# A change to a kernel

A Trainium2 kernel in raw Bass. Each change is traced through the code before it is run; then its result is given, and at the end why.

## The inputs

From the reference program:

~~~python
kernel_name = 'mk_early_fusion_embed_d1_tok_img256_r4_73974f'
~~~

The reference program's inputs, by name, type and shape:

~~~text
x: float32 [64, 64, 64, 3]
x_txt: int32 [64, 77]
L0_tok_fc0_w: float32 [3, 32]
L0_tok_fc0_b: float32 [32]
L0_tok_ln0_g: float32 [32]
L0_tok_ln0_b: float32 [32]
L0_tok_w1r: float32 [4, 32, 32, 12, 12]
L0_tok_w1i: float32 [4, 32, 32, 12, 12]
L0_tok_w2r: float32 [4, 32, 32, 12, 12]
L0_tok_w2i: float32 [4, 32, 32, 12, 12]
L0_tok_conv_w: float32 [4, 32, 32]
L0_tok_conv_b: float32 [4, 32]
L0_tok_ln_g: float32 [4, 32]
L0_tok_ln_b: float32 [4, 32]
L0_tok_fc1_w: float32 [32, 128]
L0_tok_fc1_b: float32 [128]
L0_tok_fc2_w: float32 [128, 64]
L0_tok_fc2_b: float32 [64]
L0_tok_fc3_w: float32 [64, 1]
L0_tok_fc3_b: float32 [1]
L0_txt_token_emb: float32 [8000, 64]
L0_txt_instr_emb: float32 [1024, 64]
L0_txt_arg_emb: float32 [1024, 64]
L0_txt_gamma: float32 [64]
L0_txt_beta: float32 [64]
L0_attn_W_qkv: float32 [192, 64]
L0_attn_W_proj: float32 [64, 64]
L0_attn_b_proj: float32 [64]
L0_attn_temperature: float32 [1]
L0_ffn_route_id: int32 [64]
L0_ffn_Wi: float32 [128, 64]
L0_ffn_bi: float32 [128]
L0_ffn_Wr: float32 [2, 16, 128, 128]
L0_ffn_br: float32 [2, 16, 128]
L0_ffn_Ws: float32 [2, 1, 128, 128]
L0_ffn_bs: float32 [2, 1, 128]
L0_ffn_Wo: float32 [64, 128]
L0_ffn_bo: float32 [64]
~~~

## The kernel

This version passes the check below. Parts that the changes do not touch are left out, as marked.

~~~python
import numpy as np
import concourse.bass as bass
from concourse import mybir
from contextlib import ExitStack, nullcontext
F32 = mybir.dt.float32
I32 = mybir.dt.int32
ALU = mybir.AluOpType
ACT = mybir.ActivationFunctionType
AX = mybir.AxisListType
IMGS, Y, X, C = 64, 64, 64, 32
PAIRS = IMGS // 2
KX, KYH = 12, 12
KY = 2 * KYH
MODES = KYH * KX
LAYERS = 4
CH = C // 2
STEM = 0
# ... lines 18 to 26 left out
def at_least(eng, sem, value):
    if isinstance(value, int) and value <= 0:
        return
    eng.wait_ge(sem, value)
def waits_apart(eng, passed):
    eng.sem_inc(passed, 1)
def couple(step, i, per, pairs=2):
# ... lines 34 to 36 left out
def each_step(eng, step, drain, per):
    couple(step, 0, per)
    couple(step, 1, per)
    with eng.Fori(2, COUPLES - 1) as i:
        couple(step, i, per)
    couple(step, COUPLES - 1, per)
    couple(step, COUPLES, per, drain)
def behind(i, p, j, lag, per):
    n, j = divmod(per * p + j - lag, per)
    i, p = i + n // 2, n % 2
    if isinstance(i, int) and not 0 <= i < COUPLES:
        return None
    return i, p, j
def token_network(nc, t, tokens):
    with ExitStack() as ctx:
        def sb(name, shape, dt=F32):
            return ctx.enter_context(nc.sbuf_tensor(name, shape, dt))
        def sem(name):
            return ctx.enter_context(nc.semaphore(name))
# ... lines 56 to 72 left out
        sums, root, inv, step = ([sb(f"{n}{h}", [128, 2, 16]) for h in range(2)] for n in ("sums", "root", "inv", "step"))
# ... lines 74 to 133 left out
        ps = ctx.enter_context(nc.psum_tensor("ps", [128, 8, 512], F32))
        def is_last(s):
            return isinstance(s, int) and s == LAYERS
        def main_ps(s, h, u):
            return ps[:, u if is_last(s) else 2 * h + u, :]
        def quad_ps(h):
            return ps[:, 0, 128 * h:128 * h + 128]
        def channel_ps(q):
            return ps[:, 1 + q, 0:256]
        t_mid, t_last = ps[:, 4, :], ps[:, 2, :]
        z_mid, z_last = [ps[:, 5 + c, :] for c in range(2)], [ps[:, 6 + c, 0:128] for c in range(2)]
        x_ps = ps[:, 6, 0:2 * MODES]
        a_ps = ps[:, 7, 0:8 * TRIG * 2]
        hx_ps = ps[:, 5, 0:256]
        xs_ps = ps[:, 6:8, 0:MODES]
        ax_ps, xk_ps = ps[:, 7, MODES:MODES + XCH * TRIG * 2], ps[:, 7, 512 - MODES:512]
        f1_ps, f2_ps, f3_ps = ps[:, 4:8, :], ps[:, 4:6, :], ps[:, 3, :]
# ... lines 151 to 185 left out
        x_ready = sem("x_ready")
# ... lines 187 to 223 left out
        def where(i, p, h, lag):
            c = behind(i, p, h, lag, 2)
            return c and (2 * c[0] + c[1], c[2])
# ... lines 227 to 254 left out
        def _(sp):
# ... lines 256 to 289 left out
            def stem_step(i, p, h):
                g = 2 * i + p
                if behind(i, p, h, 0, 2):
                    if p == 0 and h == 0:
                        load_w(0, i)
                    if h == 1 and (nxt := behind(i, p, 0, -4, 2)):
# ... lines 296 to 298 left out
                if h == 0 and not (isinstance(i, int) and g == 0) and behind(i, p, h, 0, 2) and (nxt := behind(i, p, h, -2, 2)):
# ... lines 300 to 302 left out
                if c := where(i, p, h, 3):
                    store_h(0, *c)
            each_step(sp, stem_step, 2, 2)
# ... lines 306 to 322 left out
            def layer_pass(s):
                between(s, False)
                def step(i, p, h):
                    g = 2 * i + p
                    if p == 0 and h == 0 and behind(i, p, h, 0, 2):
                        load_w(s, i)
                    if nxt := where(i, p, h, -2):
# ... lines 330 to 332 left out
                    if h == 1 and behind(i, p, h, 0, 2) and (nxt := where(i, p, 0, -4)):
# ... lines 334 to 336 left out
                    if h == 0:
                        for lag in (3, 2):
                            if c := where(i, p, h, lag):
                                store_h(s, *c)
                each_step(sp, step, 2, 2)
            def last_pass(s):
                between(s, True)
                def step(i, p, h):
                    g = 2 * i + p
                    if behind(i, p, h, 0, 2) and (nxt := where(i, p, h, -4)):
# ... lines 347 to 353 left out
                    if h == 0 and (c := behind(i, p, 1, 4, 2)):
# ... lines 355 to 370 left out
                each_step(sp, step, 2, 2)
# ... lines 372 to 378 left out
        def _(pe):
            pe.wait_ge(const_in, NCONST)
            pe.wait_ge(consts_ready, CONSTS)
            def keep_awake(bank, columns, count):
                for _ in range(count):
                    if columns > 128:
                        moving = ident[:].unsqueeze(1).to_broadcast([128, columns // 128, 128])
                    else:
                        moving = ident[:, 0:columns]
                    nc.tensor.matmul(bank[:, 0:columns], ident[:], moving, start=True, stop=True)
# ... lines 389 to 434 left out
            def i1(s, g, first, end):
                if first == 0:
                    pe.wait_ge(gt_ready, rank(s, g) - PAIRS + 1)
                    pe.wait_ge(x_ready, PAIRS * s if isinstance(g, int) and g < 3 else rank(s, g) - 2)
# ... lines 439 to 462 left out
                pe.wait_ge(norm_ready, n + 2)
                pe.wait_ge(hc_ready, n + k)
                for a in range(4):
                    src = zt[h][:].rearrange("p u (n r) -> p (u n) r", r=8)[:, :, 2 * a + k]
                    last = nc.tensor.transpose(t_last[:, 128 * a:128 * a + 128], src, ident[:])
                last.then_inc(t_ready, 1)
            def f1(s, b, g, j):
                if j == 0:
                    pe.wait_ge(hp_ready, 4 * rank(s, g) + 4)
                pe.wait_ge(a_ready, 4 * rank(s, g) + j)
                for k in range(8):
                    for a in range(2):
                        for u in range(2):
                            row = 64 * a + 32 * u
                            last = nc.tensor.matmul(a_ps[row:row + 32, 2 * TRIG * k:2 * TRIG * k + 2 * TRIG],
                                                    hp[b][:, u, 8 * j + k].rearrange("p v r -> p (v r)"),
                                                    d1[:, a].rearrange("p x s -> p (x s)"),
                                                    start=True, stop=True, tile_position=(0, row))
                last.then_inc(a_psr, 1)
            def f2(s, b, g, m):
                if m == 0:
                    pe.wait_ge(a_ready, 4 * rank(s, g) + 4)
                    at_least(pe, x_ready, rank(s, g))
                for a in range(6):
                    for c in range(2):
                        o = KY * (6 * m + a)
                        last = nc.tensor.matmul(x_ps[64 * c:64 * c + 64, o:o + KY],
                                                asb[b][:, KX * m + 2 * a + c].rearrange("y c s -> y (c s)"),
                                                cy[:], start=True, stop=True, tile_position=(0, 64 * c))
                if m == 1:
                    last.then_inc(x_psr, 1)
            def turn_x(b, g, h):
                pe.wait_ge(norm_ready, 4 * g + 2 * h + 2)
                at_least(pe, hx_ready, 2 * g + h)
                for r in range(8):
                    q, a = divmod(r, 2)
                    last = nc.tensor.matmul(hx_ps[32 * q:32 * q + 16, 128 * a:128 * a + 128],
                                            hx[b].rearrange("p u k v r -> p (u k v) r")[:, :, 8 * h + r], ident[:],
                                            start=True, stop=True, tile_position=(0, 32 * q))
                last.then_inc(hx_psr, 1)
            def channels_out(g, h):
                pe.wait_ge(hx_ready, 2 * g + h + 1)
                at_least(pe, hc_ready, 4 * g + 2 * h)
                for q in range(4):
                    k = slice(32 * q, 32 * q + 32)
                    last = nc.tensor.matmul(channel_ps(q), f0x[k, 0, :], hxT[h][k], start=True, stop=True, tile_position=(32 * q, 0))
                    if q % 2:
                        last.then_inc(t_ready, 1)
            def f1_x(b, g):
                pe.wait_ge(norm_ready, 4 * g + 4)
                at_least(pe, xk_ready, g)
                for k in range(XCH):
                    for a in range(2):
                        for u in range(2):
                            row = 64 * a + 32 * u
                            last = nc.tensor.matmul(ax_ps[row:row + 32, 2 * TRIG * k:2 * TRIG * k + 2 * TRIG],
                                                    hx[b][:, u, k].rearrange("p v r -> p (v r)"),
                                                    d1[:, a].rearrange("p x s -> p (x s)"),
                                                    start=True, stop=True, tile_position=(0, row))
                last.then_inc(a_psr, 1)
            def f2_x(g):
                pe.wait_ge(a_ready, g + 1)
                at_least(pe, x_ready, g)
                for a in range(6):
                    for m in range(2):
                        for c in range(2):
                            row = 64 * m + 32 * c
                            last = nc.tensor.matmul(xk_ps[row:row + 2 * XCH, KY * a:KY * a + KY],
                                                    asx[:, KX * m + 2 * a + c].rearrange("y k s -> y (k s)"),
                                                    cy[:], start=True, stop=True, tile_position=(0, row))
                last.then_inc(xk_psr, 1)
            def modes_out(g):
                pe.wait_ge(xk_ready, g + 1)
                at_least(pe, x_ready, g)
                pe.wait_ge(a_ready, min(g + 2, PAIRS) if isinstance(g, int) else g + 2)
                for m in range(2):
                    k = slice(64 * m, 64 * m + 32 + 2 * XCH)
                    last = nc.tensor.matmul(xs_ps[:, m, :], f0x[k, 1, :], xk[k], start=True, stop=True, tile_position=(64 * m, 0))
                last.then_inc(x_psr, 1)
            def stem():
# ... lines 543 to 552 stand in the diff
                        f1_x(c[1], 2 * c[0] + c[1])
                    if c := behind(i, p, h, 2, 2):
# ... lines 555 to 563 stand in the diff
                    return nullcontext() if isinstance(g, int) else pe.If(g >= 2)
                def where_next(g):
                    return nullcontext() if isinstance(g, int) else pe.If(g < PAIRS - 1)
                def step(g):
                    edge = isinstance(g, int)
                    here = not edge or g < PAIRS
                    old, older = not edge or 1 <= g <= PAIRS, not edge or g >= 2
                    if here:
                        conv(s, 0, g, 0)
                    drain = edge and g == PAIRS
                    if older:
                        with where_older(g):
                            turn(s, 0, g - 2, 1, 1)
                            f2(s, 0, g - 2, 0)
                    if drain:
                        keep_awake(z_mid[0], 256, 1)
                    if old:
                        turn(s, 0, g - 1, 0, 0)
                    if older:
                        with where_older(g):
                            f2(s, 0, g - 2, 1)
                    if drain:
                        keep_awake(z_mid[0], 256, 1)
                    if old:
                        turn(s, 0, g - 1, 0, 1)
                    if drain:
                        keep_awake(z_mid[0], 512, 1)
                    if here:
                        widen(s, 0, g, 1)
                    if old:
                        f1(s, 0, g - 1, 0)
                    if here:
                        conv(s, 0, g, 1)
                    for j, piece in enumerate(((0, 6), (6, 11), (11, 16))):
                        if here:
                            with where_next(g):
                                i1(s, g + 1, *piece)
                        if drain:
                            keep_awake(z_mid[0], 128, 2)
                        if old and j == 2:
                            turn(s, 0, g - 1, 1, 0)
                        if old:
                            f1(s, 0, g - 1, j + 1)
                    if edge and g == 0:
                        keep_awake(ps[:, 7, :], 512, 3)
                    if edge and g == PAIRS + 1:
                        keep_awake(z_mid[0], 256, 1)
                    if not edge or g < PAIRS - 1:
                        with where_next(g):
                            widen(s, 0, g + 1, 0)
                widen(s, 0, 0, 0)
                step(0)
                with pe.Fori(1, PAIRS) as g:
                    step(g)
                step(PAIRS)
                step(PAIRS + 1)
            def mix(s):
                before = KY // 2 * (s - 1)
                pe.wait_ge(x_ready, PAIRS * s)
                pe.wait_ge(w_cent, COUPLES * s)
                pe.wait_ge(hc_ready, 4 * PAIRS * s)
                waits_apart(pe, passed)
                for e in range(KY // 2):
                    if e >= 4:
                        for b in range(2):
                            pe.wait_ge(gs_ready[b], before + e - 3)
                        waits_apart(pe, passed)
                    for a in range(6):
                        for j in range(2):
                            for b in range(2):
                                k, mode = slice(64 * b, 64 * b + 64), KY * a + 2 * e + j
                                last = nc.tensor.matmul(
                                    ps[64 * j:64 * j + 64, 2 * (e % 4) + b, 64 * a:64 * a + 64],
                                    xsb[k, mode, :], wsb[k, mode].rearrange("k s c -> k (s c)"),
                                    start=True, stop=True, tile_position=(64 * b, 64 * j))
                    last.then_inc(mix_ready, 1)
                pe.wait_ge(gs_ready[0], before + KY // 2 - 3)
                waits_apart(pe, passed)
                keep_awake(ps[:, 0, :], 512, 6)
                for b in range(2):
# ... lines 644 to 678 left out
            def last_pass(s):
                def step(i, p, h):
                    g = 2 * i + p
                    heads, c, nxt = where(i, p, h, 2), where(i, p, h, 1), where(i, p, h, -2)
                    for k in range(2):
                        if heads:
                            fc1_rows(*heads, k)
                        if k == 0 and behind(i, p, h, 0, 2):
                            widen(s, p, g, h)
                            conv(s, p, g, h)
                        if k == 1 and (d := where(i, p, h, 3)):
# ... lines 690 to 696 left out
                each_step(pe, step, 2, 2)
# ... lines 698 to 706 left out
                for e in range(2):
                    i1_last(0, 0, h, e)
            pe.wait_ge(zl_ready, 8)
            last_pass(LAYERS)
        @block.scalar
        def _(act):
            act.wait_ge(const_in, NCONST)
            act.wait_ge(consts_ready, CONSTS)
            def square(s, g, h, u):
                q = 2 * rank(s, g) + h
                act.wait_ge(main_ready, q + 1)
                at_least(act, var_ready, 2 * q + u - 1)
                if is_last(s):
                    dst = sql[u][:, :, 0:C, :].rearrange("p v c r -> p v (c r)")
                else:
                    dst = sq[u][:, 0:C, :].rearrange("p (v c) n -> p v (c n)", v=2)
                nc.scalar.activation(dst, main_ps(s, h, u).rearrange("p (v n) -> p v n", v=2), ACT.Square
                                     ).then_inc(sq_ready, 1)
            def gelu(s, g, h, u):
                if u == 0 and h == 0:
                    act.wait_ge(a_psr, 4 * rank(s, g))
                if u == 0 and h == 1:
                    act.wait_ge(t_ready, 4 * rank(s, g))
                act.wait_ge(zt_ready, 4 * (rank(s, g) - PAIRS) + 2 * h + u + 1)
                nc.scalar.activation(hp_unit(0, h, u), zt[h][:, u].rearrange("p (n r) -> p n r", r=8), ACT.Gelu
                                     ).then_inc(hp_ready, 1)
            def hc_copy(s, g, h, k):
                if k == 0:
                    at_least(act, h_out[h], 16 * rank(s, g))
                act.wait_ge(t_ready, 4 * rank(s, g) + 2 * h + k + 1)
                dst = ho[h][:, 4 * k:4 * k + 4].rearrange("p a n -> p (a n)")
                if s is STEM:
                    src = ps[:, 1 + 2 * k:3 + 2 * k, 0:256]
                    nc.scalar.activation(dst.rearrange("p (q n) -> p q n", q=2), src, ACT.Identity, bias=stem_gb[:, 1:2], scale=stem_gb[:, 0:1]
                                         ).then_inc(hc_ready, 1)
                else:
                    nc.scalar.copy(dst, t_mid).then_inc(hc_ready, 1)
            def stem_root(g, h):
                act.wait_ge(var_ready, 4 * g + 2 * h + 2)
                nc.scalar.activation(root[h][:], sums[h][:], ACT.Sqrt).then_inc(root_ready, 1)
            def affine(g, h, k):
                act.wait_ge(t_ready, 4 * rank(LAYERS, g) + 2 * h + k + 1)
                nc.scalar.activation(ho[h][:, 4 * k:4 * k + 4].rearrange("p a n -> p (a n)"), t_last, ACT.Identity,
                                     bias=lnp[:, 1:2], scale=lnp[:, 0:1]).then_inc(hc_ready, 1)
            def a_copy(s, b, g, j):
                act.wait_ge(a_psr, 4 * rank(s, g) + j + 1)
                nc.scalar.copy(asb[b][:, :, 8 * j:8 * j + 8, :].rearrange("p x g s -> p g x s"),
                               a_ps.rearrange("p (g x s) -> p g x s", g=8, s=2)).then_inc(a_ready, 1)
            def z_copy(s, g):
                act.wait_ge(z_psr, rank(s, g) - PAIRS + 1)
                nc.scalar.copy(z_part(zb[0], CH, CH), z_mid[1][0:64 + 2 * TRIG].rearrange("k (c e n) -> k c e n", c=CH, e=2)
                               ).then_inc(zb_ready[1], 1)
            def x_copy(s, g):
                act.wait_ge(x_psr, rank(s, g) + 1)
                dst = xsb[:, :, bass.ds(2 * g, 2)]
                if s is STEM:
                    nc.scalar.activation(dst, xs_ps.rearrange("p m k -> p k m"), ACT.Copy, scale=stem_gb[:, 2:3]).then_inc(x_ready, 1)
                else:
                    nc.scalar.copy(dst, x_ps.rearrange("p (m k) -> p k m", m=2)).then_inc(x_ready, 1)
            def coefficients(s, g, n):
                if n == 0:
                    act.wait_ge(gt_in[0], 96 * (rank(s, g) - PAIRS + 1))
                dst, src = gt[0][:, :, :, n, :], gin[:, :, n].rearrange("k m a c -> k c m a")
                if n == 0:
                    nc.scalar.copy(dst, src)
                else:
                    nc.scalar.activation(dst, src, ACT.Copy, scale=side[:]).then_inc(gt_ready, 1)
            def hx_copy(g, h):
                act.wait_ge(hx_psr, 2 * g + h + 1)
                at_least(act, t_ready, 4 * g + 2 * h - 2)
                nc.scalar.copy(hxT[h], hx_ps).then_inc(hx_ready, 1)
            def ax_copy(g):
                act.wait_ge(a_psr, g + 1)
                at_least(act, xk_psr, g)
                nc.scalar.copy(asx.rearrange("p x k s -> p k x s"), ax_ps.rearrange("p (k x s) -> p k x s", k=XCH, s=2)
                               ).then_inc(a_ready, 1)
            def xk_copy(g):
                act.wait_ge(xk_psr, g + 1)
                at_least(act, x_psr, g)
                nc.scalar.copy(xk, xk_ps).then_inc(xk_ready, 1)
# ... lines 787 to 792 stand in the diff
                        stem_root(g, h)
                    if out:
                        hc_copy(STEM, *out, 1)
                    if h == 1 and (c := where(i, p, h, 2)):
                        ax_copy(c[0])
                    if c := where(i, p, h, 2):
# ... lines 799 to 807 stand in the diff
                def even(i, p):
                    here, old, older, nxt = (where(i, p, 0, lag) for lag in (0, 2, 4, -2))
                    if here:
                        square(s, here[0], 0, 0)
                    if older:
                        hc_copy(s, older[0], 1, 1)
                    if here:
                        square(s, here[0], 0, 1)
                    if old:
                        gelu(s, old[0], 1, 0)
                        hc_copy(s, old[0], 0, 0)
                    if here and nxt:
                        coefficients(s, nxt[0], 0)
                    if old:
                        gelu(s, old[0], 1, 1)
                        hc_copy(s, old[0], 0, 1)
                    if older:
                        x_copy(s, older[0])
                    if here and nxt:
                        coefficients(s, nxt[0], 1)
                def odd(i, p):
                    here, old, nxt = (where(i, p, 0, lag) for lag in (0, 2, -2))
                    if old:
                        a_copy(s, 0, old[0], 0)
                    if here:
                        square(s, here[0], 1, 0)
                        square(s, here[0], 1, 1)
                    if old:
                        a_copy(s, 0, old[0], 1)
                        a_copy(s, 0, old[0], 2)
                    if nxt:
                        z_copy(s, nxt[0])
                    if old:
                        hc_copy(s, old[0], 1, 0)
                        a_copy(s, 0, old[0], 3)
                    if here:
                        gelu(s, here[0], 0, 0)
                        gelu(s, here[0], 0, 1)
                each_step(act, lambda i, p, h: odd(i, p) if h else even(i, p), 2, 2)
            def mix(s):
                for e in range(KY // 2):
                    stored(act, s, e)
                    act.wait_ge(mix_ready, KY // 2 * (s - 1) + e + 1)
                    nc.scalar.copy(gs[e % ROWBUFS][:, :, 1], by_group(ps[:, 2 * (e % 4) + 1, 0:KX * C])).then_inc(gs_ready[1], 1)
                    if e > 0:
                        store_rows(act, s, e - 1, 1)
                store_rows(act, s, KY // 2 - 1, 1)
                all_stored(act, s)
                load_rows(act, 0, 0, 1)
            def conv_weights(s):
                act.wait_ge(main_ready, 2 * PAIRS * s)
                nc.scalar.copy(cwl[:], cw[:, bass.ds(s - 1, 1)].rearrange("p a n -> p (a n)")).then_inc(cw_ready, 1)
            def gelu1(g, h, k):
                act.wait_ge(f1_psr, 4 * g + 2 * h + k + 1)
                for u in range(2):
                    nc.scalar.activation(a1[:, 2 * u:2 * u + 2, :], f1_ps[:, 2 * u:2 * u + 2, :], ACT.Gelu, bias=fc1b[:]
                                         ).then_inc(a1_ready, 1)
            def gelu2(g, h, k):
                act.wait_ge(f2_psr, 4 * g + 2 * h + k + 1)
                at_least(act, f3_psr, 2 * g + h - 1)
                nc.scalar.activation(a2h[h][k][:], f2_ps, ACT.Gelu, bias=fc2b[:]).then_inc(a2_ready, 1)
            def last_pass(s):
                def step(i, p, h):
                    heads, c = where(i, p, h, 2), where(i, p, h, 1)
                    for k in range(2):
                        if heads:
                            gelu1(*heads, k)
                        if k == 0 and behind(i, p, h, 0, 2):
                            square(s, 2 * i + p, h, 0)
                            square(s, 2 * i + p, h, 1)
                        if heads:
                            gelu2(*heads, k)
                        if c:
                            affine(*c, k)
                each_step(act, step, 2, 2)
            stem()
            act.sem_inc(hp_ready, 4 * PAIRS)
            act.wait_ge(late_in, NLATE)
            with act.Fori(1, LAYERS) as s:
                conv_weights(s)
# ... lines 888 to 898 left out
        def _(dve):
# ... lines 900 to 991 left out
            nc.vector.memset(ps[:, 4:8, :], 0.0).then_inc(consts_ready, 1)
# ... lines 993 to 1085 left out
            def w_sum(s, i):
                dve.wait_ge(w_in, 16 * (COUPLES * s + i + 1))
                if not (isinstance(i, int) and i == 0 and s is STEM):
# ... lines 1089 to 1091 left out
            def stem():
                def step(i, p, h):
                    old = behind(i, p, h, 1, 2)
                    here = behind(i, p, h, 0, 2)
# ... lines 1096 to 1101 left out
                    if p == 0 and h == 1 and here:
                        w_sum(STEM, i)
# ... lines 1104 to 1109 left out
            def layer(s):
                def even(i, p):
                    here, old = where(i, p, 0, 0), where(i, p, 0, 1)
# ... lines 1113 to 1124 left out
                def odd(i, p):
                    here, old = where(i, p, 1, 0), where(i, p, 1, 1)
# ... lines 1127 to 1138 left out
                    if nxt := where(i, p, 0, -2):
# ... lines 1140 to 1144 left out
                each_step(dve, lambda i, p, h: odd(i, p) if h else even(i, p), 2, 2)
            def last_pass(s):
                def step(i, p, h):
                    c, nxt = where(i, p, h, 1), where(i, p, h, -2)
# ... lines 1149 to 1151 left out
                    if behind(i, p, h, 0, 2):
# ... lines 1153 to 1155 left out
                    if behind(i, p, h, 0, 2):
                        reduce(s, 2 * i + p, h, 1)
                    if h == 1 and (soon := where(i, p, 0, -4)):
                        coefficients(p, soon[0])
                    if d := where(i, p, h, 3):
# ... lines 1161 to 1167 left out
                each_step(dve, step, 2, 2)
# ... lines 1169 to 1173 left out
            def mix(s):
                for e in range(KY // 2):
                    stored(dve, s, e)
                    dve.wait_ge(mix_ready, KY // 2 * (s - 1) + e + 1)
                    copy = nc.vector.tensor_copy(gs[e % ROWBUFS][:, :, 0], by_group(ps[:, 2 * (e % 4), 0:KX * C]))
# ... lines 1179 to 1186 left out
            dve.wait_ge(x_ready, PAIRS)
# ... lines 1188 to 1204 left out
        def _(pool):
# ... lines 1206 to 1211 left out
            def w_centre(s, i):
                k = COUPLES * s + i
                chunk = wsb[:, bass.ds(i * WCH, WCH)]
                if s is STEM and isinstance(i, int) and i == 0:
# ... lines 1216 to 1226 left out
            def run_pass(s, final=False):
                def step(i, p, h):
                    if behind(i, p, h, 0, 2):
# ... lines 1230 to 1233 left out
                each_step(pool, step, 0, 2)
            def stem():
                paced = 4 * (COUPLES - 2)
                for i in range(COUPLES):
                    for j in range(4):
                        if j == 1:
                            w_centre(STEM, i)
# ... lines 1241 to 1270 left out
def attention_and_experts(nc, t, tokens, out):
    with ExitStack() as ctx:
        def sb(name, shape, dt=F32):
            return ctx.enter_context(nc.sbuf_tensor(name, shape, dt))
        def sem(name):
            return ctx.enter_context(nc.semaphore(name))
# ... lines 1277 to 1323 left out
        ps = ctx.enter_context(nc.psum_tensor("pst", [128, 8, 512], F32))
        s_ps = ps[:, 0:2, 0:4 * KEYS]
        p_ps = ps[0:KEYS, 2:4, :]
        o_ps = ps[:, 4, 0:3 * HEADS * (HD + 1)]
        fr_ps = [ps[:, 5, :], ps[:, 6, :]]
        ff_ps = ps[:, 7, :]
# ... lines 1330 to 1381 left out
        def at(i, p, b, lag):
            return behind(i, p, b, lag, 3)
# ... lines 1384 to 1386 left out
        def _(sp):
# ... lines 1388 to 1415 left out
            each_step(sp, step, 3, 3)
# ... lines 1417 to 1419 left out
        def _(pe):
# ... lines 1421 to 1554 left out
            each_step(pe, step, 2, 3)
        @block.scalar
        def _(act):
# ... lines 1558 to 1630 left out
            each_step(act, step, 2, 3)
        @block.vector
        def _(dve):
# ... lines 1634 to 1746 left out
            each_step(dve, step, 3, 3)
        @block.gpsimd
        def _(pool):
# ... lines 1750 to 1794 left out
            each_step(pool, step, 2, 3)
def layouts(inp):
# ... lines 1797 to 1860 left out
    for b_ in range(3):
# ... lines 1862 to 1864 left out
        for m in range(2):
            mask[64 * m:64 * m + BLK, b_] = np.where(far, -1e30, 0)
    out["mask"] = mask
    head = np.where(np.arange(64)[:, None] // HD == np.arange(HEADS), HD ** -0.5, 0)
# ... lines 1869 to 1886 left out
    weight = np.where(kx == 0, 1.0, 2.0)[:, None] / (64 * 64)
# ... lines 1888 to 1915 left out
~~~

## The check

Each version is built for the chip and then run in the instruction-level simulator with its race detector on. The run must end, and the outputs must be finite and agree with the reference within bounds. A version can fail by a data race, a semaphore race, a deadlock, NaN or inf, wrong values, a read of memory that it has not written, or a refusal by the build. The simulator fills memory that was never written with NaN and refuses most reads of bytes that still belong to an earlier tile. The race detector takes semaphore waits and drains, with what follows from them, as order. Queue order serves between TensorE's matmuls and transposes, except in the row-tile case below; on another engine it does not order a compute instruction's write after an earlier compute instruction's read, whatever the distance. It also counts as data races, when nothing orders them, two engines on one PSUM bank and 32-partition quadrant, reads included; two matmuls from different row tiles of one tiling mode into one bank and quadrant; and two Pool instructions in which different Q7 cores both read or both write the same 16 partitions, the cores being counted from each operand's start partition. A wait on an engine's compute instruction covers its earlier compute instructions. Most reads of SBUF or PSUM bytes last written under another tensor's name are refused, padding included.

## Change 1, to the kernel above

~~~diff
--- before.py
+++ after.py
@@ -543,10 +543,12 @@
                 def step(i, p, h):
                     if behind(i, p, h, 0, 2):
                         widen_stem(p, i, h)
-                    if p == 1 and h == 1 and behind(i, p, h, 0, 2):
-                        at_least(pe, x_ready, 2 * i - 1)
+                    if h == 0 and (c := where(i, p, h, 5)):
+                        modes_out(c[0])
+                    if h == 1 and (c := where(i, p, h, 3)):
+                        at_least(pe, x_ready, c[0] - 1)
                         waits_apart(pe, passed)
-                        keep_awake(xs_ps[:, 0, :], 112, 3)
+                        keep_awake(ps[:, 6, :], 256, 1)
                     if c := where(i, p, h, 3):
                         channels_out(*c)
                     if h == 1 and (c := behind(i, p, h, 2, 2)):
@@ -555,9 +557,7 @@
                         turn_x(c[1], 2 * c[0] + c[1], h)
                     if h == 0 and (c := where(i, p, h, 3)):
                         f2_x(c[0])
-                    if h == 1 and (c := where(i, p, h, 4)):
-                        modes_out(c[0])
-                each_step(pe, step, 2, 2)
+                each_step(pe, step, 3, 2)
                 pe.sem_inc(a_psr, 3 * PAIRS)
             def layer(s):
                 def where_older(g):
@@ -787,6 +787,8 @@
             def stem():
                 def step(i, p, h):
                     g, out = 2 * i + p, where(i, p, h, 3)
+                    if h == 0 and (c := where(i, p, h, 5)):
+                        x_copy(STEM, c[0])
                     if out:
                         hc_copy(STEM, *out, 0)
                     if behind(i, p, h, 0, 2):
@@ -799,9 +801,7 @@
                         hx_copy(*c)
                     if h == 0 and (c := where(i, p, h, 3)):
                         xk_copy(c[0])
-                    if h == 1 and (c := where(i, p, h, 4)):
-                        x_copy(STEM, c[0])
-                each_step(act, step, 2, 2)
+                each_step(act, step, 3, 2)
                 act.sem_inc(a_ready, 3 * PAIRS)
                 act.sem_inc(sq_ready, 4 * PAIRS)
             def layer(s):
~~~

### Trace

1. The diff, in its order.
- PE stem, first hunk: `keep_awake(xs_ps[:, 0, :], 112, 3)` under `p == 1 and h == 1` becomes `keep_awake(ps[:, 6, :], 256, 1)` at every h == 1 that has a `where(i, p, h, 3)`. It touches bank 6 columns 0:256, `x_ready` and `passed`. `modes_out` (banks 6 and 7, `x_psr`) enters at h == 0, lag 5.
- PE stem, second hunk: `modes_out` at h == 1, lag 4 goes, and the drain goes from 2 to 3.
- ACT stem, first hunk: `x_copy(STEM, c[0])` (reads banks 6 and 7, writes `xsb`, increments `x_ready`) enters first at h == 0, lag 5.
- ACT stem, second hunk: the lag 4 copy goes, and the drain goes from 2 to 3.

2. Which pair does lag 5 name? Write G = 2i + p. At h = 0, p = 0, `divmod(-5, 2)` is (-3, 1), giving i-2 and p = 1, so g = 2i-3 = G-3. At p = 1, `divmod(-3, 2)` is (-2, 1), giving i-1 and p = 0, so again G-3. The old lag 4 at (G, 1) gave `divmod(-3, 2)` or `divmod(-1, 2)`, that is G-2. The old call at the end of (G, 1) and the new call in (G+1, 0) therefore carry the same g. On ACT the new `x_copy` stands first in its step, so the ACT sequence is unchanged. On PE, `modes_out` moves only past `widen_stem(G+1, 0)`.

3. Are all 32 pairs covered? At i = 0 both p give a negative i, hence None. At i = 1, p = 0 gives i = -1, None, and p = 1 gives g = 0 (G = 3). The symbolic loop starts at i = 2 with g = 1 and ends at i = 14, p = 1 with g = 26. Couple 15 gives 27 and 28. Drain couple 16 gives 29 at p = 0 and 30 at p = 1. With p = 2, `divmod(4 - 5, 2)` is (-1, 1), i = 15, p = 1, g = 31. The old drain of 2 would have lost g = 31; both engines now use 3. The body of `couple` is left out, but its last parameter is a pair count, and `each_step(sp, step, 3, 3)` also passes 3.

4. Does the extra pair p = 2 run anything unwanted? On PE, lag 0 gives i = 17, None. Lag 3 at h = 0 gives n = 0, i = 16, None; at h = 1 it gives n = 1, i = 16, None. Lag 2 gives i = 16, None, for both h. On ACT the same lags cover `out`, `ax_copy`, `hx_copy` and `xk_copy`, and `stem_root` stands under lag 0. Only `modes_out(31)` and `x_copy(31)` run.

5. New PE order.
- (G,0): `widen_stem(G,0)`, `modes_out(G-3)`, `channels_out(G-2,1)`, `turn_x(G-1,0)`, `f2_x(G-2)`.
- (G,1): `widen_stem(G,1)`, wait `x_ready >= G-2`, keep awake, `channels_out(G-1,0)`, `f1_x(G-1)`, `turn_x(G-1,1)`.

ACT order.
- (G,0): `x_copy(G-3)`, `hc_copy(G-2,1,0)`, `stem_root(G,0)`, `hc_copy(G-2,1,1)`, `hx_copy(G-1,0)`, `xk_copy(G-2)`.
- (G,1): `hc_copy(G-1,0,0)`, `stem_root(G,1)`, `hc_copy(G-1,0,1)`, `ax_copy(G-1)`, `hx_copy(G-1,1)`.

6. Can the keep-awake matmul overwrite xs before it is copied, or collide in bank 6? Its guard is `at_least(pe, x_ready, c[0] - 1)`. At h = 1, lag 3 gives c[0] = G-1, so the value is G-2, which is met once `x_copy(G-3)` completes. The newest earlier `modes_out` on the queue is that of G-3.
- G = 1: value -1, skipped; no modes have been produced.
- G = 2: value 0, skipped; the first `modes_out` comes at G = 3.
- G = 3: value 1, so `x_copy(0)` has read bank 6.
- G = 4, the first symbolic step: 2(i-1)+1-1 = 2, so `x_copy(1)` is done.
- G = 32: value 30, so `x_copy(29)` is done. At G = 33 the lag yields None.

No unread result stands in bank 6 at any of these points, and the next ACT read of it waits on a later `x_psr`. The Trainium skill's PSUM page makes the bank and quadrant the unit of collision, so the wider 0:256 span brings no further printed reader in. The `memset` of `ps[:, 4:8, :]` is covered by the opening `consts_ready` wait.

7. Does `modes_out(G-3)` overwrite the dummy result properly? It follows the keep-awake of (G-1,1) in the queue, and uses `start=True` over columns 0:144. The TensorE page of the Trainium skill states that matmuls start and complete in program order. Keep-awake takes all 128 rows, while `modes_out` uses two row tiles, m = 0 into bank 6 and m = 1 into bank 7, so two row tiles of one mode never share a bank here. The x values stay intact.

8. Bank 7 at the new place of `modes_out(g)`, g = G-3. Its waits are `xk_ready >= G-2` (`xk_copy(G-3)` done), `x_ready >= G-3` (`x_copy(G-4)` done) and `a_ready >= G-1` (`ax_copy(G-2)` done). `f1_x(G-2)` at (G-1,1) is the last earlier writer and has been read. For g = 31 the `min` gives 32. Then `f2_x(G-2)` waits `x_ready >= G-2`, so `x_copy(G-3)` has left bank 7 before it writes; `f1_x(G-1)` stands behind that wait on the queue. All ACT reads of bank 7 are separated from PE writes.

9. Deadlock: the keep-awake now waits at even G too. It needs `x_copy(G-3)`, the first ACT item of (G,0), which needs `modes_out(G-3)` at PE (G,0) and all of ACT (G-1,1). The last of those, `hx_copy(G-2,1)`, needs `turn_x(G-2,1)`, issued at PE (G-1,1). Every need points backwards. `modes_out(G-3)` needs `ax_copy(G-2)`, in ACT (G-1,1), fed by `f1_x(G-2)` at PE (G-1,1). `xk_copy(G-2)` needs `x_psr >= G-2`, incremented before `f2_x(G-2)`. No cycle closes. The waits inside `widen_stem` are left out; only if it waited on `x_copy(G-3)` or later ACT work could the move matter, and nothing printed shows that.

10. Operands of the new matmul: columns = 256 > 128, so moving is `ident[:].unsqueeze(1).to_broadcast([128, 2, 128])`, 256 columns, and the output is 1 KiB of one 2 KiB bank. The form is the one used with `z_mid[0]`, 256. It is legal, and `ident` is guarded by the opening waits.

11. Semaphores: `x_psr` and `x_ready` still receive 32 increments, each from one engine in order. `passed` gets 32 stem increments from PE instead of 16; no printed line waits on it. Hand-over: `sem_inc(a_psr, 3 * PAIRS)` and `sem_inc(a_ready, 3 * PAIRS)` still follow the whole stem, and the `PAIRS` waits on `x_ready` can be met because g = 31 is drained on both sides.

12. Weighing. The riskiest new access is the more frequent write to bank 6 at even G; it is closed by `at_least(pe, x_ready, c[0] - 1)`, which covers exactly the newest `modes_out`. The relocated calls keep their g, and the drain grew with the lag. What remains is the unseen bodies of `widen_stem` and `couple`. The forecast is a pass.

Verdict before the run: it passes the check (chance of passing: 91 in 100).

### Result

The version passed the check. It also gave the right result on a Trainium2 chip.

## Why change 1 passed

A near version deadlocked:

~~~text
DeadlockException: Deadlock detected!
simulate(): machine quiescent with 9 timeline(s) still parked — deadlock:
  Core 0: ACT waits for PE, PE waits for ACT.
  The program has branches, so an instruction said to be still to come may never run.
  Core 0: ACT is stuck at I-5694 (Activation, kernel.py:740): t_ready (Sem126) is 4 and must be >= 5. PE I-1316 (Matmult, kernel.py:508) would add 1, but comes 4 instructions after I-1311, where PE is stuck; 68 more instructions would add to it.
[cut]
~~~

From that version to this one:

~~~diff
--- before.py
+++ after.py
@@ -547,5 +547,5 @@
                         modes_out(c[0])
                     if h == 1 and (c := where(i, p, h, 3)):
-                        at_least(pe, x_ready, c[0])
+                        at_least(pe, x_ready, c[0] - 1)
                         waits_apart(pe, passed)
                         keep_awake(ps[:, 6, :], 256, 1)
~~~

The tightest place is the added wait before the dummy matmul on bank 6. At step (G,1), `where(i, p, h, 3)` gives c[0] = G-1, while the newest `modes_out` already queued is that of pair G-3. `at_least(pe, x_ready, c[0] - 1)` asks for G-2, met exactly by `x_copy` of pair G-3. So bank 6 has been read before `keep_awake(ps[:, 6, :], 256, 1)` writes it, and nothing later is needed.

The near version asks for `c[0]`, G-1. At G = 1 that is 0 and is skipped. At G = 2 it is 1, which needs `x_copy` of pair 0, fed by `modes_out(0)`, which stands on PE only at G = 3. PE stops there. The next block is `channels_out` of pair 1, h 0. Pair 0 gave four `t_ready` increments, and `hc_copy` for pair 1 waits for 4 * 1 + 0 + 0 + 1 = 5: the message's "is 4 and must be >= 5", with the supplying PE matmul 4 instructions past the stuck one.

The rule comes from the code: an in-order queue must not wait for a count whose increment depends on an instruction that stands later on that same queue. The message agrees with it; the printed part does not name the semaphore on which PE waits.

The trace in hindsight. The forecast was right. Step 6 decided it, by setting the value G-2 against the newest queued `modes_out`, and step 9 added that every need points backwards. Recounted: lag 5 gives G-3, the third drain step gives pair 31, and the wait values are -1, 0, 1, 2 and 30 at G = 1, 2, 3, 4 and 32. Step 9 left open the waits inside `widen_stem`, and step 3 took the last parameter of `couple` as a pair count; both bodies are left out. The simulator pass shows that neither blocks this order under the checker, and the separate chip run gave the right result.

To carry over. When a wait is added or its call moved by a lag in a software pipeline, compute at the first trips which producer call is the newest already issued on the waiting queue. The awaited count must reach that call to protect its result, and must not exceed it.
